# A change to a kernel

A Trainium2 kernel in raw Bass. Each change is traced through the code before it is run; then its result is given, and at the end why.

## The inputs

The reference program's inputs, by name, type and shape:

~~~text
L0_attn_hidden_states: float32 [4, 256, 512]
L0_attn_Wq: float32 [512, 4096]
L0_attn_bq: float32 [4096]
L0_attn_Wk: float32 [512, 4096]
L0_attn_bk: float32 [4096]
L0_attn_Wv: float32 [512, 4096]
L0_attn_bv: float32 [4096]
L0_attn_Wo: float32 [4096, 512]
L0_attn_bo: float32 [512]
L0_attn_gq: float32 [4096]
L0_attn_gk: float32 [4096]
L0_ffn_lora_A: float32 [8, 16, 512]
L0_ffn_lora_B: float32 [8, 512, 16]
L0_ffn_W: float32 [512, 512]
L0_ffn_bias: float32 [512]
L0_ffn_lora_weights: float32 [8]
L0_c: float32 [4, 512]
L0_wmod: float32 [512, 3072]
~~~

## The kernel

This version passes the check below. Parts that the changes do not touch are left out, as marked.

~~~python
import concourse.bass as bass
from concourse import mybir
from concourse.alu_op_type import AluOpType as ALU
from contextlib import ExitStack
F32 = mybir.dt.float32
F32R = mybir.dt.float32r
ACT = mybir.ActivationFunctionType
AX = mybir.AxisListType
B, S, D = 4, 256, 512
H, HD = 32, 128
INNER = H * HD
T = B * S
P = 128
KT = D // P
NT = T // P
QT = S // P
HALF = T // 2
NG = H // 2
UNITS = 2 * B
NU = NG * UNITS
LN_EPS, RMS_EPS = 1e-5, 1e-6
SOFTMAX_SCALE = HD ** -0.5
NR, RANK = 8, 16
LORA_SCALE = 2.0
PARTS = ((0, 0), (0, 1), (1, 0))
SA, CA, GA, SB, CB, GB = range(6)
def after(eng, sem, n):
    if isinstance(n, int) and n <= 0:
        return
    eng.wait_ge(sem, n)
def loop_peeled(eng, n, body):
    body(0)
    with eng.Fori(1, n - 1) as i:
        body(i)
    body(n - 1)
def adaln_block(nc, x, wq, bq, wk, bk, wv, bv, wo, bo, gq, gk, lora_a, lora_b, w_ffn, b_ffn,
                lora_w, c, wmod, out):
    ctx = ExitStack()
    with ctx:
        def sb(name, shape, dt=F32):
            return ctx.enter_context(nc.sbuf_tensor(name, shape, dt))
        def sem(name):
            return ctx.enter_context(nc.semaphore(name))
        qk_dram = nc.dram_tensor("qk_spill", [H, 2, P, T], F32, kind="Internal").ap()
        gate_dram = nc.dram_tensor("gate_rows", [2, B, D], F32, kind="Internal").ap()
        hT = [sb("hT_hi", [P, KT, T], F32R), sb("hT_lo", [P, KT, T], F32R)]
        attn = sb("attn", [P, NT, D])
# ... lines 48 to 67 left out
        mod2 = sb("mod2", [P, 2, KT, B])
        stats = sb("stats", [P, NT, 6])
        mv = sb("mv", [P, NT, 2])
        norm = sb("norm", [P, 4, NT])
# ... lines 72 to 84 left out
        x_sb = qk_raw[:, :, :, :].rearrange("p j w t -> p (j w t)").rearrange("p (n d) -> p n d", n=NT)
        wmod_a = attn[:, :, :].rearrange("p n d -> p (n d)").rearrange("p (k m) -> p k m", k=KT)
        wmod_b = wstage[:, :].rearrange("p (k m) -> p k m", k=KT)
# ... lines 88 to 95 left out
        gates = wstage[:, :].rearrange("p (g b d) -> p g b d", g=2, b=B)
        bias_bc = wo_raw[:, 0, :]
# ... lines 98 to 100 left out
        bank = [ctx.enter_context(nc.psum_tensor(f"bank{i}", [P, 512], F32)) for i in range(8)]
# ... lines 102 to 104 left out
        aux_bank = [bank[6], bank[7]]
        x_in = [sem(f"x_in{i}") for i in range(NT // 2)]
        small_in, mod_in = sem("small_in"), sem("mod_in")
# ... lines 108 to 113 left out
        mod_mm, mod_ready = sem("mod_mm"), sem("mod_ready")
# ... lines 115 to 123 left out
        wv_hi, wv_lo, wo_hi, wo_lo = sem("wv_hi_done"), sem("wv_lo_done"), sem("wo_hi_done"), sem("wo_lo_done")
# ... lines 125 to 130 left out
        v_mm, v_hi, v_lo = sem("v_mm"), sem("v_hi_done"), sem("v_lo_done")
        wo_mm, attn_added = sem("wo_mm"), sem("attn_added")
        ffn_in, ffn_mm, ffn_hi, ffn_lo = sem("ffn_in"), sem("ffn_mm"), sem("ffn_hi"), sem("ffn_lo")
        gate_stored, gate_in, bias_in, x_again = sem("gate_stored"), sem("gate_in"), sem("bias_in"), sem("x_again")
        gate_ready, gate_w_in = sem("gate_ready"), sem("gate_w_in")
        var2, root2, xn2, h2_mm, h2_affine, h2_hi, h2_lo = (
            sem("var2"), sem("root2"), sem("xn2"), sem("h2_mm"), sem("h2_affine"), sem("h2_hi"), sem("h2_lo"))
        hl_mm, hl_hi, hl_lo = sem("hl_mm"), sem("hl_hi"), sem("hl_lo")
        bias_gated, x_biased, out_mm, out_gated, out_ready, stored = (
            sem("bias_gated"), sem("x_biased"), sem("out_mm"), sem("out_gated"), sem("out_ready"), sem("stored"))
        x_tiles = x.rearrange("b (q p) d -> p (b q) d", p=P)
        out_tiles = out.rearrange("b (q p) d -> p (b q) d", p=P)
        wmod_t = wmod.rearrange("(k p) m -> p k m", p=P)
# ... lines 144 to 146 left out
        def at(ap, i):
            if isinstance(i, int):
                return ap[i]
            return ap[bass.ds(i, 1)].rearrange("o ... -> (o ...)") if len(ap.shape) == 1 else drop(ap[bass.ds(i, 1)])
        def drop(ap):
            names = "abcdefg"[:len(ap.shape) - 1]
            return ap.rearrange(f"o {' '.join(names)} -> (o {names[0]}) {' '.join(names[1:])}")
        block = ctx.enter_context(nc.Block())
        @block.sync
        def _(sp):
            for t in range(0, NT, 2):
                sp.dma_start(x_sb[:, t:t + 2, :], x_tiles[:, t:t + 2, :]).then_inc(x_in[t // 2], 16)
            def load_w(h, j):
                for w in range(2):
                    sp.dma_start(w_raw[:, j, w], at(w_t[w], h)).then_inc(w_in[j], 16)
            for j in range(2):
                load_w(j, j)
            def pair_a(g):
                for j in range(2):
                    h = 2 * g + j
                    if not (isinstance(g, int) and g == NG - 1):
                        after(sp, w_lo, 2 * h + 2)
                        load_w(h + 2, j)
                    for w in range(2):
                        after(sp, scaled, 4 * h + 2 * w + 2)
                        sp.dma_start(at(qk_dram, h)[w], qk_raw[:, j, w, :]).then_inc(spilled[j], 16)
            loop_peeled(sp, NG, pair_a)
            after(sp, w_lo, 2 * H)
            sp.dma_start(wmod_b[:, :, :], wmod_t[:, :, SB * D:(CB + 1) * D]).then_inc(mod_in, 16)
            def load_qk(g, j):
                for w in range(2):
                    sp.dma_start(qk_raw[:, j, w, :], at(qk_dram, 2 * g + j)[w]).then_inc(qk_in[j], 16)
            for j in range(2):
                after(sp, spilled[j], 32 * NG)
            for j in range(2):
                load_qk(0, j)
            after(sp, rms_mm, 1)
            sp.dma_start(attn[:, :, :], bo.rearrange("(a b d) -> a b d", a=1, b=1).to_broadcast([P, NT, D])).then_inc(bo_in, 16)
            def pair_b(g):
                last = isinstance(g, int) and g == NG - 1
                if not last:
                    for j in range(2):
                        after(sp, qk_lo, 2 * (2 * g + j) + 2)
                        load_qk(g + 1, j)
            loop_peeled(sp, NG, pair_b)
            after(sp, qk_lo, 2 * (H - 1))
            sp.dma_start(ffn_raw, w_ffn.rearrange("(o p) d -> p o d", p=P)).then_inc(ffn_in, 16)
            after(sp, qk_lo, 2 * H)
            sp.dma_start(lora_a_raw, lora_a.rearrange("n r d -> (n r) d")).then_inc(ffn_in, 16)
            for n in range(NR):
                sp.dma_start(lora_b_raw.rearrange("p (o n r) -> p o n r", n=NR, r=RANK)[:, :, n, :],
                             lora_b[n].rearrange("(o p) r -> p o r", p=P)).then_inc(ffn_in, 16)
            after(sp, wo_lo, NG)
            sp.dma_start(bias_bc, b_ffn.rearrange("(a d) -> a d", a=1).to_broadcast([P, D])).then_inc(bias_in, 16)
            after(sp, ffn_mm, 6)
            for t in range(0, NT, 2):
                sp.dma_start(x_sb[:, t:t + 2, :], x_tiles[:, t:t + 2, :]).then_inc(x_again, 16)
            after(sp, gate_ready, 2)
            sp.dma_start(gate_dram.rearrange("g b d -> b g d"), gate_row[:, :, :]).then_inc(gate_stored, 16)
            sp.wait_ge(gate_stored, 16)
            for g in range(2):
                sp.dma_start(gates[:, g], gate_dram[g].rearrange("(a b) d -> a b d", a=1).to_broadcast([P, B, D])).then_inc(gate_in, 16)
            for t in range(NT):
                after(sp, out_ready, t + 1)
                sp.dma_start(out_tiles[:, t, :], attn[:, t, :]).then_inc(stored, 16)
            sp.wait_ge(stored, 16 * NT)
        @block.gpsimd
        def _(pool):
            nc.gpsimd.memset(ones[:], 1.0).then_inc(ones_ready, 1)
            nc.gpsimd.memset(ident[:], 0.0).then_inc(ident_ready, 1)
            pool.wait_ge(ident_ready, 1)
            nc.gpsimd.affine_select(out=ident[:], in_=ident[:], compare_op=ALU.not_equal, fill=1.0, base=0,
                                    pattern=[[-1, P]], channel_multiplier=1).then_inc(ident_ready, 1)
# ... lines 220 to 231 left out
            def split_lo(dst, raw, hi, done):
                nc.gpsimd.tensor_tensor(dst, raw, hi.bitcast(F32), ALU.subtract).then_inc(done, 1)
            def norm_k(g, j):
                after(pool, qk_in[j], 32 * (g + 1))
                nc.gpsimd.tensor_tensor(qk_raw[:, j, 1, :], qk_raw[:, j, 1, :], rk[:, :], ALU.mult).then_inc(k_normed, 1)
            def lo_qk(g, j):
                for w in range(2):
                    after(pool, qk_hi, 2 * (2 * g + j) + w + 1)
                    split_lo(qks[1][:, j, w, :], qk_raw[:, j, w, :], qks[0][:, j, w, :], qk_lo)
            def lo_wv(g):
                after(pool, wv_hi, g + 1)
                split_lo(wvs[1][:, :, :], wv_raw[:, :, :], wvs[0][:, :, :], wv_lo)
            def lo_wo(g):
                after(pool, wo_hi, g + 1)
                split_lo(wos[1][:, :, :], wo_raw[:, :, :], wos[0][:, :, :], wo_lo)
# ... lines 247 to 252 left out
            def pair_b(g):
                last = isinstance(g, int) and g == NG - 1
                if not last:
                    after(pool, wv_lo, g + 1)
                    pool.dma_start(wv_raw[:, :, :], at(wv_t, g + 1)).then_inc(wv_in, 16)
                    norm_k(g + 1, 0)
                    lo_wv(g + 1)
                    lo_qk(g + 1, 0)
                lo_wo(g)
                if not last:
                    after(pool, wo_lo, g + 1)
                    pool.dma_start(wo_raw[:, :, :], at(wo_t, g + 1)).then_inc(wo_in, 16)
                    norm_k(g + 1, 1)
                    lo_qk(g + 1, 1)
                else:
                    after(pool, mod_ready, 4)
                    for i, m in enumerate((GA, GB)):
                        pool.dma_start(wmod_b[:, :, i * D:(i + 1) * D], wmod_t[:, :, m * D:(m + 1) * D]).then_inc(gate_w_in, 16)
            loop_peeled(pool, NG, pair_b)
            pool.wait_ge(gate_in, 32)
            pool.wait_ge(bias_in, 16)
            for b in range(B):
                after(pool, x_biased, 2 * b - 2)
                nc.gpsimd.tensor_tensor(gb_bias[:, b % 2], gates[:, 1, b], bias_bc, ALU.mult).then_inc(bias_gated, 1)
                pool.wait_ge(bias_gated, b + 1)
                for t in (2 * b, 2 * b + 1):
                    pool.wait_ge(xn2, t + 1)
                    nc.gpsimd.tensor_tensor(x_sb[:, t], x_sb[:, t], gb_bias[:, b % 2], ALU.add).then_inc(x_biased, 1)
        @block.scalar
        def _(act):
# ... lines 283 to 314 left out
            def hi_copy(dst, src, done):
                nc.scalar.activation(dst, src, ACT.Copy).then_inc(done, 1)
            def hi_wv(g):
                after(act, wv_in, 16 * (g + 1))
                after(act, v_mm, 8 * g)
                hi_copy(wvs[0][:, :, :], wv_raw[:, :, :], wv_hi)
            def hi_wo(g):
                after(act, wo_in, 16 * (g + 1))
                after(act, wo_mm, 8 * g)
                hi_copy(wos[0][:, :, :], wo_raw[:, :, :], wo_hi)
# ... lines 325 to 334 left out
            def hi_v(n, s):
                after(act, v_mm, n + 1)
                hi_copy(v[0][:, s, :], aux_bank[s % 2][:, 0:2 * HD], v_hi)
# ... lines 338 to 346 left out
            def hi_pT(u, i):
                after(act, pT_mm, u + 1)
                after(act, o_mm, u - 1)
                hi_copy(pT[0][:, i % 2, :, :], pT_bank[i % 2][:, :].rearrange("p (k q) -> p k q", k=QT), pT_hi)
            def hi_o(u, i, h):
                j, b = divmod(i, B)
                after(act, o_mm, u + 1)
                if b == 0:
                    after(act, vec_now_b, h + 1)
                nc.scalar.activation(oT[0][:, j, b * S:(b + 1) * S], o_bank[i % 2][:, 0:S], ACT.Identity,
                                     bias=vec_now[:, j, 4:5]).then_inc(o_hi, 1)
            hi_wv(0)
            loop_peeled(act, NG, pair_a)
            for s in range(2):
                hi_v(s, s)
            act.wait_ge(rms_var, 1)
            nc.scalar.activation(rms[:, 1, :], rms[:, 0, :], ACT.Sqrt).then_inc(rms_root, 1)
            hi_qk(0, 0, 0)
            for s in range(2, 4):
# ... lines 366 to 375 left out
            def pair_b(g):
                first, last = isinstance(g, int) and g == 0, isinstance(g, int) and g == NG - 1
                for i in range(UNITS):
                    u = UNITS * g + i
                    if not (last and i + 1 >= UNITS):
                        hi_pT(u + 1, (i + 1) % UNITS)
                    if i == 0 and not last:
                        hi_wv(g + 1)
                    if i in (1, 2) and not last:
                        hi_qk(g + 1, 0, i - 1)
                    if i == 4:
                        hi_wo(g)
                    if i in (5, 6) and not last:
                        hi_qk(g + 1, 1, i - 5)
                    if not (last and i + 3 >= UNITS):
                        exp(g, u + 3, (i + 3) % UNITS)
                    hi_o(u, i, 2 * g + i // B)
                    if i >= B and not last:
                        for t in range(2):
                            s = 2 * (i - B) + t
                            hi_v(8 * (g + 1) + s, s)
                    if i >= B and last:
                        for n in (2 * (i - B), 2 * (i - B) + 1):
                            hi_ffn(n)
            def hi_ffn(n):
                if n >= 6:
                    return
                act.wait_ge(ffn_mm, n + 1)
                ps = aux_bank[n % 2]
                if n < 4:
                    hi_copy(ffnT[0][:, n, :], ps[:, :], ffn_hi)
                elif n == 4:
                    hi_copy(aT[0], ps[:, :], ffn_hi)
                else:
                    act.wait_ge(dve_step, 1)
                    nc.scalar.activation(bT[0], ps[:, :], ACT.Copy, scale=lora_coef[:, 1:2]).then_inc(ffn_hi, 1)
            loop_peeled(act, NG, pair_b)
            def root(b):
                act.wait_ge(var2, b + 1)
                nc.scalar.activation(norm[:, 1, 2 * b:2 * b + 2], norm[:, 0, 2 * b:2 * b + 2], ACT.Sqrt).then_inc(root2, 1)
            def affine(b):
                for half in range(2):
                    n = 2 * b + half
                    act.wait_ge(h2_mm, n + 1)
                    after(act, h2_lo, n - 1)
                    for i in range(2):
                        k = 2 * half + i
                        nc.scalar.activation(h2_tmp[:, n % 2, i * S:(i + 1) * S], bank[half][:, i * S:(i + 1) * S],
                                             ACT.Identity, scale=mod2[:, 1, k, b:b + 1],
                                             bias=mod2[:, 0, k, b:b + 1]).then_inc(h2_affine, 1)
                    act.wait_ge(h2_affine, 2 * n + 2)
                    nc.scalar.activation(hT[0][:, 2 * half:2 * half + 2, b * S:(b + 1) * S],
                                         h2_tmp[:, n % 2, :].rearrange("p (k t) -> p k t", k=2), ACT.Copy).then_inc(h2_hi, 1)
            def hi_hl(b):
                act.wait_ge(hl_mm, b + 1)
                hi_copy(hlT[0][:, b * S:(b + 1) * S], bank[2 + b % 2][:, 0:S], hl_hi)
            for b in range(B + 2):
                if b < B:
                    root(b)
                if 1 <= b <= B:
                    affine(b - 1)
                if b >= 2:
                    hi_hl(b - 2)
        @block.vector
        def _(dve):
            steps = [0]
            def link(ins):
                steps[0] += 1
                ins.then_inc(dve_step, 1)
                dve.wait_ge(dve_step, steps[0])
            def newton(y, var, tmp):
                link(nc.vector.tensor_tensor(tmp, y, y, ALU.mult))
                link(nc.vector.tensor_tensor(tmp, tmp, var, ALU.mult))
                link(nc.vector.tensor_scalar(tmp, tmp, -0.5, 1.5, ALU.mult, ALU.add))
                return nc.vector.tensor_tensor(y, y, tmp, ALU.mult)
# ... lines 451 to 474 left out
            def modulation(dst, ps, n):
                cols = ps[:, 0:2 * KT * B].rearrange("p (m k b) -> p m k b", m=2, k=KT)
                dve.wait_ge(mod_mm, n + 1)
                nc.vector.tensor_copy(dst[:, 0], cols[:, 0]).then_inc(mod_ready, 1)
                nc.vector.tensor_scalar(dst[:, 1], cols[:, 1], 1.0, None, ALU.add).then_inc(mod_ready, 1)
# ... lines 480 to 489 left out
            def take_vectors(h, j, done):
                src = vec[:, :, h:h + 1] if isinstance(h, int) else vec[:, :, bass.ds(h, 1)]
                nc.vector.tensor_scalar(vec_now[:, j, :], src.rearrange("p a o -> p (a o)"), 1.0, None, ALU.mult).then_inc(done, 1)
# ... lines 493 to 523 left out
            def lo_v(n, s):
                after(dve, v_hi, n + 1)
                nc.vector.tensor_tensor(v[1][:, s, :], aux_bank[s % 2][:, 0:2 * HD], v[0][:, s, :].bitcast(F32),
                                        ALU.subtract).then_inc(v_lo, 1)
# ... lines 528 to 547 left out
            def maxima(u, i):
                b = i % B
                after(dve, score_mm, u + 1)
                nc.vector.tensor_reduce(rowmax[:, i % 2, :], s_bank[i % 2][:, :].rearrange("p (q s) -> p q s", q=QT),
                                        AX.X, ALU.max).then_inc(max_done, 1)
                after(dve, max_done, u + 1)
                nc.vector.tensor_tensor(negmax[:, i % 2, :], rowmax[:, i % 2, :], qscale[:, 1, QT * b:QT * (b + 1)],
                                        ALU.mult).then_inc(negmax_done, 1)
            def normalise(u, i):
                after(dve, exp_done, QT * (u + 1))
                nc.vector.reciprocal(rowinv[:, i % 2, :], rowsum[:, i % 2, :]).then_inc(inv_done, 1)
                after(dve, inv_done, u + 1)
                for q in range(QT):
                    last = nc.vector.tensor_scalar(prob[:, i % 2, q, :], prob[:, i % 2, q, :], rowinv[:, i % 2, q:q + 1],
                                                   None, ALU.mult)
                last.then_inc(prob_ready, 1)
            def lo_pT(u, i):
                after(dve, pT_hi, u + 1)
                nc.vector.tensor_tensor(pT[1][:, i % 2, :, :], pT_bank[i % 2][:, :].rearrange("p (k q) -> p k q", k=QT),
                                        pT[0][:, i % 2, :, :].bitcast(F32), ALU.subtract).then_inc(pT_lo, 1)
            def lo_o(u, i, h):
                j, b = divmod(i, B)
                after(dve, o_hi, u + 1)
                after(dve, vec_now_b, h + 1)
                nc.vector.scalar_tensor_tensor(out=oT[1][:, j, b * S:(b + 1) * S], in0=o_bank[i % 2][:, 0:S],
                                               scalar=vec_now[:, j, 4:5], in1=oT[0][:, j, b * S:(b + 1) * S].bitcast(F32),
                                               op0=ALU.add, op1=ALU.subtract).then_inc(o_lo, 1)
            def add_attn(g, t):
                after(dve, wo_mm, 8 * g + t + 1)
                nc.vector.tensor_tensor(attn[:, t, :], aux_bank[t % 2][:, :], attn[:, t, :], ALU.add).then_inc(attn_added, 1)
            maxima(0, 0)
            maxima(1, 1)
            modulation(mod2, bank[3], 1)
            normalise(0, 0)
            normalise(1, 1)
            lo_pT(0, 0)
# ... lines 584 to 586 left out
            def pair_b(g):
                first, last = isinstance(g, int) and g == 0, isinstance(g, int) and g == NG - 1
                for i in range(UNITS):
                    u = UNITS * g + i
                    if not (last and i + 1 >= UNITS):
                        lo_pT(u + 1, (i + 1) % UNITS)
                    if not (last and i + 3 >= UNITS):
                        maxima(u + 3, (i + 3) % UNITS)
                    if i < B and not first:
                        for t in (2 * i, 2 * i + 1):
                            add_attn(g - 1, t)
                    if not (last and i + 3 >= UNITS):
                        normalise(u + 3, (i + 3) % UNITS)
                    if i % B == 0:
                        after(dve, o_hi, UNITS * (g - 1) + i + B)
                        take_vectors(2 * g + i // B, i // B, vec_now_b)
                    lo_o(u, i, 2 * g + i // B)
                    if i >= B and not last:
                        for s in (2 * (i - B), 2 * (i - B) + 1):
                            lo_v(8 * (g + 1) + s, s)
                    if i >= B and last:
                        for n in (2 * (i - B), 2 * (i - B) + 1):
                            lo_ffn(n)
            def lo_ffn(n):
                ps = aux_bank[n % 2]
                if n < 6:
                    dve.wait_ge(ffn_hi, n + 1)
                if n < 4:
                    nc.vector.tensor_tensor(ffnT[1][:, n, :], ps[:, :], ffnT[0][:, n, :].bitcast(F32), ALU.subtract).then_inc(ffn_lo, 1)
                elif n == 4:
                    nc.vector.tensor_tensor(aT[1], ps[:, :], aT[0].bitcast(F32), ALU.subtract).then_inc(ffn_lo, 1)
                elif n == 5:
                    nc.vector.scalar_tensor_tensor(out=bT[1], in0=ps[:, :], scalar=lora_coef[:, 1:2], in1=bT[0].bitcast(F32),
                                                   op0=ALU.mult, op1=ALU.subtract).then_inc(ffn_lo, 1)
                else:
                    m = n - 6
                    dve.wait_ge(ffn_mm, n + 1)
                    link(nc.vector.tensor_copy(gate_row[:, m, :], ps[0:B, :]))
                    link(nc.vector.tensor_scalar(gate_sign[:, m, :], gate_row[:, m, :], 0.0, 2.0, ALU.is_ge, ALU.mult))
                    link(nc.vector.tensor_scalar(gate_sign[:, m, :], gate_sign[:, m, :], 1.0, None, ALU.subtract))
                    link(nc.vector.tensor_tensor(gate_row[:, m, :], gate_row[:, m, :], gate_sign[:, m, :], ALU.mult))
                    nc.vector.scalar_tensor_tensor(out=gate_row[:, m, :], in0=gate_row[:, m, :], scalar=0.25,
                                                   in1=gate_sign[:, m, :], op0=ALU.max, op1=ALU.mult).then_inc(gate_ready, 1)
            loop_peeled(dve, NG, pair_b)
            def residual(b):
                for t in (2 * b, 2 * b + 1):
                    add_attn(NG - 1, t)
                    dve.wait_ge(attn_added, 8 * (NG - 1) + t + 1)
                    link(nc.vector.tensor_tensor(attn[:, t, :], attn[:, t, :], gates[:, 0, b, :], ALU.mult))
                    link(nc.vector.tensor_tensor(x_sb[:, t, :], attn[:, t, :], x_sb[:, t, :], ALU.add))
                    link(nc.vector.bn_stats(stats[:, t, :], x_sb[:, t, :]))
                    link(nc.vector.bn_aggr(mv[:, t, :], stats[:, t, :]))
                nc.vector.tensor_scalar(norm[:, 0, 2 * b:2 * b + 2], mv[:, 2 * b:2 * b + 2, 1], LN_EPS, None, ALU.add).then_inc(var2, 1)
            def normed(b):
                two = slice(2 * b, 2 * b + 2)
                dve.wait_ge(root2, b + 1)
                link(nc.vector.reciprocal(norm[:, 2, two], norm[:, 1, two]))
                link(newton(norm[:, 2, two], norm[:, 0, two], norm[:, 3, two]))
                for t in (2 * b, 2 * b + 1):
                    nc.vector.tensor_scalar(attn[:, t, :], x_sb[:, t, :], mv[:, t, 0:1], norm[:, 2, t:t + 1],
                                            ALU.subtract, ALU.mult).then_inc(xn2, 1)
            def lo_h2(b):
                for half in range(2):
                    n = 2 * b + half
                    dve.wait_ge(h2_hi, n + 1)
                    part = (slice(None), slice(2 * half, 2 * half + 2), slice(b * S, (b + 1) * S))
                    nc.vector.tensor_tensor(hT[1][part], h2_tmp[:, n % 2, :].rearrange("p (k t) -> p k t", k=2),
                                            hT[0][part].bitcast(F32), ALU.subtract).then_inc(h2_lo, 1)
            def lo_hl(b):
                dve.wait_ge(hl_hi, b + 1)
                nc.vector.tensor_tensor(hlT[1][:, b * S:(b + 1) * S], bank[2 + b % 2][:, 0:S],
                                        hlT[0][:, b * S:(b + 1) * S].bitcast(F32), ALU.subtract).then_inc(hl_lo, 1)
            def finish(b):
                for t in (2 * b, 2 * b + 1):
                    dve.wait_ge(out_mm, t + 1)
                    nc.vector.tensor_tensor(attn[:, t, :], bank[4 + t % 2][:, :], gates[:, 1, b, :], ALU.mult).then_inc(out_gated, 1)
                    dve.wait_ge(out_gated, t + 1)
                    dve.wait_ge(x_biased, t + 1)
                    nc.vector.tensor_tensor(attn[:, t, :], attn[:, t, :], x_sb[:, t, :], ALU.add).then_inc(out_ready, 1)
            dve.wait_ge(gate_in, 32)
            dve.wait_ge(x_again, 16 * (NT // 2))
            for b in range(B + 3):
                if b < B:
                    residual(b)
                if b >= 1 and b - 1 < B:
                    lo_h2(b - 1)
                if b < B:
                    normed(b)
                if b >= 2 and b - 2 < B:
                    lo_hl(b - 2)
                if b >= 3:
                    finish(b - 3)
        @block.tensor
        def _(pe):
            mm = nc.tensor.matmul
            def product(out_, lhs, rhs, steps):
                n = len(steps) * len(PARTS)
                for i, (k, (a, b)) in enumerate([(k, p) for k in steps for p in PARTS]):
                    last = mm(out_, lhs(a, k), rhs(b, k), start=i == 0, stop=i == n - 1)
                return last
# ... lines 687 to 691 left out
            for i in range(5):
                last = nc.tensor.transpose(bank[2][:, i * H:(i + 1) * H], vec_rows[:, i, :], ident[0:H, 0:H])
            last.then_inc(vec_mm, 1)
            def mod_columns(ps, w):
                for m in range(2 * KT):
                    for k in range(KT):
                        last = mm(ps[:, m * B:(m + 1) * B], w[:, k, m * P:(m + 1) * P], cT[:, k, :],
                                  start=k == 0, stop=k == KT - 1)
                return last
            def x_transposes(n):
                half, k = divmod(n, KT)
                pe.wait_ge(xn_ready, 4 * half + 4)
                for t in range(4):
                    last = nc.tensor.transpose(bank[n][:, t * P:(t + 1) * P], x_sb[:, 4 * half + t, k * P:(k + 1) * P], ident[:])
                last.then_inc(hT_mm, 1)
# ... lines 707 to 732 left out
            def values(g, s):
                n = 8 * g + s
                after(pe, wv_lo, g + 1)
                if s < 2 and isinstance(g, int) and g == 0:
                    pe.wait_ge(scaled, 4 * H)
                elif s >= 2 or (isinstance(g, int) and g == 1):
                    after(pe, v_lo, n - 1)
                else:
                    after(pe, attn_added, 8 * (g - 2) + 6 + s + 1)
                product(aux_bank[s % 2][:, 0:2 * HD], lambda a, k: hT[a][:, k, s * P:(s + 1) * P],
                        lambda b, k: wvs[b][:, k, :], range(KT)).then_inc(v_mm, 1)
# ... lines 744 to 758 left out
            def scores(g, u, i):
                j, b = divmod(i, B)
                if b == 0:
                    after(pe, qk_lo, 2 * (2 * g + j) + 2)
                for q in range(QT):
                    rows = slice(b * S + q * P, b * S + (q + 1) * P)
                    last = product(s_bank[i % 2][:, q * S:(q + 1) * S], lambda a, _: qks[a][:, j, 0, rows],
                                   lambda a, _: qks[a][:, j, 1, b * S:(b + 1) * S], [0])
                last.then_inc(score_mm, 1)
            def transposes(u, i):
                after(pe, prob_ready, u + 1)
                after(pe, pT_lo, u - 1)
                for k in range(QT):
                    for q in range(QT):
                        last = nc.tensor.transpose(pT_bank[i % 2][:, k * S + q * P:k * S + (q + 1) * P],
                                                   prob[:, i % 2, q, k * P:(k + 1) * P], ident[:])
                last.then_inc(pT_mm, 1)
            def weigh(g, u, i):
                j, b = divmod(i, B)
                after(pe, pT_lo, u + 1)
                after(pe, v_lo, 8 * g + 2 * b + 2)
                after(pe, o_lo, u - 1)
                product(o_bank[i % 2][:, 0:S], lambda a, k: v[a][:, 2 * b + k, j * HD:(j + 1) * HD],
                        lambda a, k: pT[a][:, i % 2, k, :], range(QT)).then_inc(o_mm, 1)
            def project(g, t):
                after(pe, wo_lo, g + 1)
                after(pe, o_lo, 8 * g + B + t // 2 + 1)
                if t >= 2:
                    after(pe, attn_added, 8 * g + t - 1)
                elif isinstance(g, int) and g == NG - 1:
                    pe.wait_ge(gate_ready, 2)
                else:
                    after(pe, v_lo, 8 * (g + 1) + 6 + t + 1)
                product(aux_bank[t % 2][:, :], lambda a, j: oT[a][:, j, t * P:(t + 1) * P],
                        lambda a, j: wos[a][:, j, :], range(2)).then_inc(wo_mm, 1)
            def ffn_weights(n):
                ps = aux_bank[n % 2]
                if n == 0:
                    pe.wait_ge(ffn_in, 16 * (2 + NR))
                if n < 2:
                    pe.wait_ge(attn_added, 8 * (NG - 2) + 6 + n + 1)
                elif n < 6:
                    pe.wait_ge(ffn_lo, n - 1)
                else:
                    pe.wait_ge(ffn_lo, n - 1)
                    pe.wait_ge(gate_w_in, 32)
                if n < 6:
                    for i in range(KT):
                        src = (ffn_raw[:, i, n * P:(n + 1) * P] if n < 4 else
                               (lora_a_raw if n == 4 else lora_b_raw)[:, i * P:(i + 1) * P])
                        last = nc.tensor.transpose(ps[:, i * P:(i + 1) * P], src, ident[:])
                else:
                    for k in range(KT):
                        last = mm(ps[0:B, :], cT[:, k, :], wmod_b[:, k, (n - 6) * D:(n - 5) * D],
                                  start=k == 0, stop=k == KT - 1)
                last.then_inc(ffn_mm, 1)
            pe.wait_ge(rk_ready, 2)
            scores(0, 0, 0)
            scores(0, 1, 1)
            pe.wait_ge(mod_in, 32)
            mod_columns(bank[3], wmod_b).then_inc(mod_mm, 1)
            transposes(0, 0)
            scores(0, 2, 2)
            def pair_b(g):
                first, last = isinstance(g, int) and g == 0, isinstance(g, int) and g == NG - 1
                for i in range(UNITS):
                    u = UNITS * g + i
                    if not (last and i + 1 >= UNITS):
                        transposes(u + 1, (i + 1) % UNITS)
                    if not (last and i + 3 >= UNITS):
                        scores(g + (i + 3) // UNITS, u + 3, (i + 3) % UNITS)
                    if i < B and not first:
                        for t in (2 * i, 2 * i + 1):
                            project(g - 1, t)
                    weigh(g, u, i)
                    if i >= B and not last:
                        for s in (2 * (i - B), 2 * (i - B) + 1):
                            values(g + 1, s)
                    if i >= B and last:
                        for n in (2 * (i - B), 2 * (i - B) + 1):
                            ffn_weights(n)
            loop_peeled(pe, NG, pair_b)
            for t in range(2):
                project(NG - 1, t)
            def h2_transposes(b):
                pe.wait_ge(xn2, 2 * b + 2)
                for half in range(2):
                    n = 2 * b + half
                    after(pe, h2_affine, 2 * (n - 2) + 2)
                    for i in range(2):
                        for q in range(QT):
                            k = 2 * half + i
                            last = nc.tensor.transpose(bank[half][:, i * S + q * P:i * S + (q + 1) * P],
                                                       attn[:, 2 * b + q, k * P:(k + 1) * P], ident[:])
                    last.then_inc(h2_mm, 1)
            def lora_down(b):
                pe.wait_ge(h2_lo, 2 * b + 2)
                after(pe, hl_lo, b - 1)
                product(bank[2 + b % 2][:, 0:S], lambda a, k: aT[a][:, k * P:(k + 1) * P],
                        lambda a, k: hT[a][:, k, b * S:(b + 1) * S], range(KT)).then_inc(hl_mm, 1)
            def ffn(b):
                for t in (2 * b, 2 * b + 1):
                    ps = bank[4 + t % 2]
                    after(pe, out_gated, t - 1)
                    rows = slice(t * P, (t + 1) * P)
                    for k in range(KT):
                        for a, c_ in PARTS:
                            mm(ps[:, :], hT[a][:, k, rows], ffnT[c_][:, k, :], start=k == 0 and a == c_, stop=False)
                    pe.wait_ge(hl_lo, b + 1)
                    for i, (a, c_) in enumerate(PARTS):
                        last = mm(ps[:, :], hlT[a][:, rows], bT[c_], start=False, stop=i == len(PARTS) - 1)
                    last.then_inc(out_mm, 1)
            for b in range(B + 2):
                if b + 1 < B:
                    for t in (2 * b + 2, 2 * b + 3):
                        project(NG - 1, t)
                if b < B:
                    h2_transposes(b)
                if 1 <= b <= B:
                    lora_down(b - 1)
                if b >= 2:
                    ffn(b - 2)
_INS = ["L0_attn_hidden_states", "L0_attn_Wq", "L0_attn_bq", "L0_attn_Wk", "L0_attn_bk", "L0_attn_Wv", "L0_attn_bv",
        "L0_attn_Wo", "L0_attn_bo", "L0_attn_gq", "L0_attn_gk", "L0_ffn_lora_A", "L0_ffn_lora_B", "L0_ffn_W",
        "L0_ffn_bias", "L0_ffn_lora_weights", "L0_c", "L0_wmod"]
def kernel(**inputs):
# ... lines 885 to 889 left out
    for name in _INS:
        a = np.ascontiguousarray(inputs[name])
        arrays[f"in_{name}"] = a
        args.append(nc.dram_tensor(f"in_{name}", a.shape, mybir.dt.from_np(a.dtype), kind="ExternalInput").ap())
    args.append(nc.dram_tensor("out_x", (B, S, D), F32, kind="ExternalOutput").ap())
# ... lines 895 to 898 left out
~~~

## The check

Each version is built for the chip and then run in the instruction-level simulator with its race detector on. The run must end, and the outputs must be finite and agree with the reference within bounds. A version can fail by a data race, a semaphore race, a deadlock, NaN or inf, wrong values, a read of memory that it has not written, or a refusal by the build. The simulator fills memory that was never written with NaN and refuses most reads of bytes that still belong to an earlier tile.

## Change 1, to the kernel above

~~~diff
--- before.py
+++ after.py
@@ -24,6 +24,7 @@
 LORA_SCALE = 2.0
 PARTS = ((0, 0), (0, 1), (1, 0))
 SA, CA, GA, SB, CB, GB = range(6)
+LAST_PAIR = {0: (6, 7), 1: (0, 1), 2: (2, 3), 3: (4, 5)}
 def after(eng, sem, n):
     if isinstance(n, int) and n <= 0:
         return
@@ -131,8 +132,11 @@
         v_mm, v_hi, v_lo = sem("v_mm"), sem("v_hi_done"), sem("v_lo_done")
         wo_mm, attn_added = sem("wo_mm"), sem("attn_added")
         ffn_in, ffn_mm, ffn_hi, ffn_lo = sem("ffn_in"), sem("ffn_mm"), sem("ffn_hi"), sem("ffn_lo")
-        gate_stored, gate_in, bias_in, x_again = sem("gate_stored"), sem("gate_in"), sem("bias_in"), sem("x_again")
+        gate_stored, gate_in, bias_in, x_again = (
+            sem("gate_stored"), sem("gate_in"), sem("bias_in"), [sem(f"x_again{i}") for i in range(B)])
+        gate_mm = sem("gate_mm")
         gate_ready, gate_w_in = sem("gate_ready"), sem("gate_w_in")
+        attn_gated, x_under, last_gated, x_done = sem("attn_gated"), sem("x_under"), sem("last_gated"), sem("x_done")
         var2, root2, xn2, h2_mm, h2_affine, h2_hi, h2_lo = (
             sem("var2"), sem("root2"), sem("xn2"), sem("h2_mm"), sem("h2_affine"), sem("h2_hi"), sem("h2_lo"))
         hl_mm, hl_hi, hl_lo = sem("hl_mm"), sem("hl_hi"), sem("hl_lo")
@@ -188,6 +192,10 @@
                     for j in range(2):
                         after(sp, qk_lo, 2 * (2 * g + j) + 2)
                         load_qk(g + 1, j)
+                if isinstance(g, int) and g == 0:
+                    after(sp, mod_ready, 4)
+                    for i, m in enumerate((GA, GB)):
+                        sp.dma_start(wmod_b[:, :, i * D:(i + 1) * D], wmod_t[:, :, m * D:(m + 1) * D]).then_inc(gate_w_in, 16)
             loop_peeled(sp, NG, pair_b)
             after(sp, qk_lo, 2 * (H - 1))
             sp.dma_start(ffn_raw, w_ffn.rearrange("(o p) d -> p o d", p=P)).then_inc(ffn_in, 16)
@@ -196,16 +204,16 @@
             for n in range(NR):
                 sp.dma_start(lora_b_raw.rearrange("p (o n r) -> p o n r", n=NR, r=RANK)[:, :, n, :],
                              lora_b[n].rearrange("(o p) r -> p o r", p=P)).then_inc(ffn_in, 16)
-            after(sp, wo_lo, NG)
-            sp.dma_start(bias_bc, b_ffn.rearrange("(a d) -> a d", a=1).to_broadcast([P, D])).then_inc(bias_in, 16)
-            after(sp, ffn_mm, 6)
-            for t in range(0, NT, 2):
-                sp.dma_start(x_sb[:, t:t + 2, :], x_tiles[:, t:t + 2, :]).then_inc(x_again, 16)
             after(sp, gate_ready, 2)
             sp.dma_start(gate_dram.rearrange("g b d -> b g d"), gate_row[:, :, :]).then_inc(gate_stored, 16)
             sp.wait_ge(gate_stored, 16)
             for g in range(2):
                 sp.dma_start(gates[:, g], gate_dram[g].rearrange("(a b) d -> a b d", a=1).to_broadcast([P, B, D])).then_inc(gate_in, 16)
+            after(sp, ffn_mm, 6)
+            for t in range(0, NT, 2):
+                sp.dma_start(x_sb[:, t:t + 2, :], x_tiles[:, t:t + 2, :]).then_inc(x_again[t // 2], 16)
+            after(sp, wo_lo, NG)
+            sp.dma_start(bias_bc, b_ffn.rearrange("(a d) -> a d", a=1).to_broadcast([P, D])).then_inc(bias_in, 16)
             for t in range(NT):
                 after(sp, out_ready, t + 1)
                 sp.dma_start(out_tiles[:, t, :], attn[:, t, :]).then_inc(stored, 16)
@@ -264,12 +272,14 @@
                     pool.dma_start(wo_raw[:, :, :], at(wo_t, g + 1)).then_inc(wo_in, 16)
                     norm_k(g + 1, 1)
                     lo_qk(g + 1, 1)
-                else:
-                    after(pool, mod_ready, 4)
-                    for i, m in enumerate((GA, GB)):
-                        pool.dma_start(wmod_b[:, :, i * D:(i + 1) * D], wmod_t[:, :, m * D:(m + 1) * D]).then_inc(gate_w_in, 16)
             loop_peeled(pool, NG, pair_b)
             pool.wait_ge(gate_in, 32)
+            for t in range(NT):
+                pool.wait_ge(attn_added, 8 * (NG - 2) + t + 1)
+                pool.wait_ge(x_again[t // 2], 16)
+                nc.gpsimd.tensor_tensor(attn[:, t], attn[:, t], gates[:, 0, t // QT], ALU.mult).then_inc(attn_gated, 1)
+                pool.wait_ge(attn_gated, t + 1)
+                nc.gpsimd.tensor_tensor(attn[:, t], attn[:, t], x_sb[:, t], ALU.add).then_inc(x_under, 1)
             pool.wait_ge(bias_in, 16)
             for b in range(B):
                 after(pool, x_biased, 2 * b - 2)
@@ -355,6 +365,9 @@
                     after(act, vec_now_b, h + 1)
                 nc.scalar.activation(oT[0][:, j, b * S:(b + 1) * S], o_bank[i % 2][:, 0:S], ACT.Identity,
                                      bias=vec_now[:, j, 4:5]).then_inc(o_hi, 1)
+            def root(b):
+                act.wait_ge(var2, b + 1)
+                nc.scalar.activation(norm[:, 1, 2 * b:2 * b + 2], norm[:, 0, 2 * b:2 * b + 2], ACT.Sqrt).then_inc(root2, 1)
             hi_wv(0)
             loop_peeled(act, NG, pair_a)
             for s in range(2):
@@ -394,9 +407,11 @@
                         for t in range(2):
                             s = 2 * (i - B) + t
                             hi_v(8 * (g + 1) + s, s)
-                    if i >= B and last:
-                        for n in (2 * (i - B), 2 * (i - B) + 1):
+                    if last:
+                        for n in LAST_PAIR.get(i, ()):
                             hi_ffn(n)
+                        if i > B + 1:
+                            root(i - B - 2)
             def hi_ffn(n):
                 if n >= 6:
                     return
@@ -410,9 +425,6 @@
                     act.wait_ge(dve_step, 1)
                     nc.scalar.activation(bT[0], ps[:, :], ACT.Copy, scale=lora_coef[:, 1:2]).then_inc(ffn_hi, 1)
             loop_peeled(act, NG, pair_b)
-            def root(b):
-                act.wait_ge(var2, b + 1)
-                nc.scalar.activation(norm[:, 1, 2 * b:2 * b + 2], norm[:, 0, 2 * b:2 * b + 2], ACT.Sqrt).then_inc(root2, 1)
             def affine(b):
                 for half in range(2):
                     n = 2 * b + half
@@ -429,13 +441,13 @@
             def hi_hl(b):
                 act.wait_ge(hl_mm, b + 1)
                 hi_copy(hlT[0][:, b * S:(b + 1) * S], bank[2 + b % 2][:, 0:S], hl_hi)
-            for b in range(B + 2):
-                if b < B:
-                    root(b)
-                if 1 <= b <= B:
-                    affine(b - 1)
-                if b >= 2:
-                    hi_hl(b - 2)
+            root(B - 2)
+            root(B - 1)
+            affine(0)
+            for b in range(B):
+                if b + 1 < B:
+                    affine(b + 1)
+                hi_hl(b)
         @block.vector
         def _(dve):
             steps = [0]
@@ -575,9 +587,28 @@
             def add_attn(g, t):
                 after(dve, wo_mm, 8 * g + t + 1)
                 nc.vector.tensor_tensor(attn[:, t, :], aux_bank[t % 2][:, :], attn[:, t, :], ALU.add).then_inc(attn_added, 1)
+            def residual(b):
+                for t in (2 * b, 2 * b + 1):
+                    dve.wait_ge(wo_mm, 8 * (NG - 1) + t + 1)
+                    dve.wait_ge(x_under, t + 1)
+                    nc.vector.tensor_tensor(x_sb[:, t, :], aux_bank[t % 2][:, :], gates[:, 0, b, :], ALU.mult).then_inc(last_gated, 1)
+                    dve.wait_ge(last_gated, t + 1)
+                    nc.vector.tensor_tensor(x_sb[:, t, :], x_sb[:, t, :], attn[:, t, :], ALU.add).then_inc(x_done, 1)
+                    dve.wait_ge(x_done, t + 1)
+                    link(nc.vector.bn_stats(stats[:, t, :], x_sb[:, t, :]))
+                    last = nc.vector.bn_aggr(mv[:, t, :], stats[:, t, :])
+                link(last)
+                nc.vector.tensor_scalar(norm[:, 0, 2 * b:2 * b + 2], mv[:, 2 * b:2 * b + 2, 1], LN_EPS, None, ALU.add).then_inc(var2, 1)
+            def normed(b):
+                two = slice(2 * b, 2 * b + 2)
+                dve.wait_ge(root2, b + 1)
+                link(nc.vector.reciprocal(norm[:, 2, two], norm[:, 1, two]))
+                link(newton(norm[:, 2, two], norm[:, 0, two], norm[:, 3, two]))
+                for t in (2 * b, 2 * b + 1):
+                    nc.vector.tensor_scalar(attn[:, t, :], x_sb[:, t, :], mv[:, t, 0:1], norm[:, 2, t:t + 1],
+                                            ALU.subtract, ALU.mult).then_inc(xn2, 1)
             maxima(0, 0)
             maxima(1, 1)
-            modulation(mod2, bank[3], 1)
             normalise(0, 0)
             normalise(1, 1)
             lo_pT(0, 0)
@@ -604,9 +635,15 @@
                     if i >= B and not last:
                         for s in (2 * (i - B), 2 * (i - B) + 1):
                             lo_v(8 * (g + 1) + s, s)
-                    if i >= B and last:
-                        for n in (2 * (i - B), 2 * (i - B) + 1):
+                    if first and i == B - 1:
+                        modulation(mod2, aux_bank[0], 1)
+                    if last:
+                        for n in LAST_PAIR.get(i, ()):
                             lo_ffn(n)
+                        if i > B:
+                            residual(i - B - 1)
+                        if i == UNITS - 1:
+                            normed(0)
             def lo_ffn(n):
                 ps = aux_bank[n % 2]
                 if n < 6:
@@ -620,7 +657,7 @@
                                                    op0=ALU.mult, op1=ALU.subtract).then_inc(ffn_lo, 1)
                 else:
                     m = n - 6
-                    dve.wait_ge(ffn_mm, n + 1)
+                    dve.wait_ge(gate_mm, m + 1)
                     link(nc.vector.tensor_copy(gate_row[:, m, :], ps[0:B, :]))
                     link(nc.vector.tensor_scalar(gate_sign[:, m, :], gate_row[:, m, :], 0.0, 2.0, ALU.is_ge, ALU.mult))
                     link(nc.vector.tensor_scalar(gate_sign[:, m, :], gate_sign[:, m, :], 1.0, None, ALU.subtract))
@@ -628,23 +665,6 @@
                     nc.vector.scalar_tensor_tensor(out=gate_row[:, m, :], in0=gate_row[:, m, :], scalar=0.25,
                                                    in1=gate_sign[:, m, :], op0=ALU.max, op1=ALU.mult).then_inc(gate_ready, 1)
             loop_peeled(dve, NG, pair_b)
-            def residual(b):
-                for t in (2 * b, 2 * b + 1):
-                    add_attn(NG - 1, t)
-                    dve.wait_ge(attn_added, 8 * (NG - 1) + t + 1)
-                    link(nc.vector.tensor_tensor(attn[:, t, :], attn[:, t, :], gates[:, 0, b, :], ALU.mult))
-                    link(nc.vector.tensor_tensor(x_sb[:, t, :], attn[:, t, :], x_sb[:, t, :], ALU.add))
-                    link(nc.vector.bn_stats(stats[:, t, :], x_sb[:, t, :]))
-                    link(nc.vector.bn_aggr(mv[:, t, :], stats[:, t, :]))
-                nc.vector.tensor_scalar(norm[:, 0, 2 * b:2 * b + 2], mv[:, 2 * b:2 * b + 2, 1], LN_EPS, None, ALU.add).then_inc(var2, 1)
-            def normed(b):
-                two = slice(2 * b, 2 * b + 2)
-                dve.wait_ge(root2, b + 1)
-                link(nc.vector.reciprocal(norm[:, 2, two], norm[:, 1, two]))
-                link(newton(norm[:, 2, two], norm[:, 0, two], norm[:, 3, two]))
-                for t in (2 * b, 2 * b + 1):
-                    nc.vector.tensor_scalar(attn[:, t, :], x_sb[:, t, :], mv[:, t, 0:1], norm[:, 2, t:t + 1],
-                                            ALU.subtract, ALU.mult).then_inc(xn2, 1)
             def lo_h2(b):
                 for half in range(2):
                     n = 2 * b + half
@@ -663,19 +683,15 @@
                     dve.wait_ge(out_gated, t + 1)
                     dve.wait_ge(x_biased, t + 1)
                     nc.vector.tensor_tensor(attn[:, t, :], attn[:, t, :], x_sb[:, t, :], ALU.add).then_inc(out_ready, 1)
-            dve.wait_ge(gate_in, 32)
-            dve.wait_ge(x_again, 16 * (NT // 2))
-            for b in range(B + 3):
+            residual(B - 1)
+            for b in range(B + 1):
+                if b + 1 < B:
+                    normed(b + 1)
                 if b < B:
-                    residual(b)
-                if b >= 1 and b - 1 < B:
-                    lo_h2(b - 1)
-                if b < B:
-                    normed(b)
-                if b >= 2 and b - 2 < B:
-                    lo_hl(b - 2)
-                if b >= 3:
-                    finish(b - 3)
+                    lo_h2(b)
+                    lo_hl(b)
+                if b >= 1:
+                    finish(b - 1)
         @block.tensor
         def _(pe):
             mm = nc.tensor.matmul
@@ -692,8 +708,8 @@
             for i in range(5):
                 last = nc.tensor.transpose(bank[2][:, i * H:(i + 1) * H], vec_rows[:, i, :], ident[0:H, 0:H])
             last.then_inc(vec_mm, 1)
-            def mod_columns(ps, w):
-                for m in range(2 * KT):
+            def mod_columns(ps, w, tiles=range(2 * KT)):
+                for m in tiles:
                     for k in range(KT):
                         last = mm(ps[:, m * B:(m + 1) * B], w[:, k, m * P:(m + 1) * P], cT[:, k, :],
                                   start=k == 0, stop=k == KT - 1)
@@ -733,6 +749,8 @@
             def values(g, s):
                 n = 8 * g + s
                 after(pe, wv_lo, g + 1)
+                if s == 0 and isinstance(g, int) and g == 1:
+                    pe.wait_ge(mod_ready, 4)
                 if s < 2 and isinstance(g, int) and g == 0:
                     pe.wait_ge(scaled, 4 * H)
                 elif s >= 2 or (isinstance(g, int) and g == 1):
@@ -783,10 +801,18 @@
             def project(g, t):
                 after(pe, wo_lo, g + 1)
                 after(pe, o_lo, 8 * g + B + t // 2 + 1)
-                if t >= 2:
+                if isinstance(g, int) and g == NG - 1:
+                    if t < 2:
+                        pe.wait_ge(ffn_lo, 4 + t + 1)
+                    else:
+                        pe.wait_ge(last_gated, t - 1)
+                elif isinstance(g, int) and g == NG - 2 and t >= 2:
+                    if t < 4:
+                        pe.wait_ge(gate_ready, t - 1)
+                    else:
+                        pe.wait_ge(ffn_lo, t - 3)
+                elif t >= 2:
                     after(pe, attn_added, 8 * g + t - 1)
-                elif isinstance(g, int) and g == NG - 1:
-                    pe.wait_ge(gate_ready, 2)
                 else:
                     after(pe, v_lo, 8 * (g + 1) + 6 + t + 1)
                 product(aux_bank[t % 2][:, :], lambda a, j: oT[a][:, j, t * P:(t + 1) * P],
@@ -795,13 +821,9 @@
                 ps = aux_bank[n % 2]
                 if n == 0:
                     pe.wait_ge(ffn_in, 16 * (2 + NR))
-                if n < 2:
-                    pe.wait_ge(attn_added, 8 * (NG - 2) + 6 + n + 1)
-                elif n < 6:
-                    pe.wait_ge(ffn_lo, n - 1)
-                else:
-                    pe.wait_ge(ffn_lo, n - 1)
+                if n == 6:
                     pe.wait_ge(gate_w_in, 32)
+                pe.wait_ge(attn_added, 8 * (NG - 2) + (n - 6 if n >= 6 else n + 2) + 1)
                 if n < 6:
                     for i in range(KT):
                         src = (ffn_raw[:, i, n * P:(n + 1) * P] if n < 4 else
@@ -811,12 +833,10 @@
                     for k in range(KT):
                         last = mm(ps[0:B, :], cT[:, k, :], wmod_b[:, k, (n - 6) * D:(n - 5) * D],
                                   start=k == 0, stop=k == KT - 1)
-                last.then_inc(ffn_mm, 1)
+                last.then_inc(ffn_mm if n < 6 else gate_mm, 1)
             pe.wait_ge(rk_ready, 2)
             scores(0, 0, 0)
             scores(0, 1, 1)
-            pe.wait_ge(mod_in, 32)
-            mod_columns(bank[3], wmod_b).then_inc(mod_mm, 1)
             transposes(0, 0)
             scores(0, 2, 2)
             def pair_b(g):
@@ -830,15 +850,25 @@
                     if i < B and not first:
                         for t in (2 * i, 2 * i + 1):
                             project(g - 1, t)
+                    if last:
+                        for n in LAST_PAIR.get(i, ()):
+                            ffn_weights(n)
+                    if i < B and first:
+                        if i == 0:
+                            pe.wait_ge(mod_in, 32)
+                            pe.wait_ge(v_lo, 8)
+                        last_mm = mod_columns(aux_bank[0], wmod_b, (2 * i, 2 * i + 1))
+                        if i == B - 1:
+                            last_mm.then_inc(mod_mm, 1)
                     weigh(g, u, i)
                     if i >= B and not last:
                         for s in (2 * (i - B), 2 * (i - B) + 1):
                             values(g + 1, s)
-                    if i >= B and last:
-                        for n in (2 * (i - B), 2 * (i - B) + 1):
-                            ffn_weights(n)
+                    if i > B and last:
+                        for t in (2 * (i - B - 1), 2 * (i - B - 1) + 1):
+                            project(g, t)
             loop_peeled(pe, NG, pair_b)
-            for t in range(2):
+            for t in range(NT - 2, NT):
                 project(NG - 1, t)
             def h2_transposes(b):
                 pe.wait_ge(xn2, 2 * b + 2)
@@ -868,16 +898,14 @@
                     for i, (a, c_) in enumerate(PARTS):
                         last = mm(ps[:, :], hlT[a][:, rows], bT[c_], start=False, stop=i == len(PARTS) - 1)
                     last.then_inc(out_mm, 1)
-            for b in range(B + 2):
+            h2_transposes(0)
+            for b in range(B):
                 if b + 1 < B:
-                    for t in (2 * b + 2, 2 * b + 3):
-                        project(NG - 1, t)
-                if b < B:
-                    h2_transposes(b)
-                if 1 <= b <= B:
-                    lora_down(b - 1)
-                if b >= 2:
-                    ffn(b - 2)
+                    h2_transposes(b + 1)
+                lora_down(b)
+                if b >= 1:
+                    ffn(b - 1)
+            ffn(B - 1)
 _INS = ["L0_attn_hidden_states", "L0_attn_Wq", "L0_attn_bq", "L0_attn_Wk", "L0_attn_bk", "L0_attn_Wv", "L0_attn_bv",
         "L0_attn_Wo", "L0_attn_bo", "L0_attn_gq", "L0_attn_gk", "L0_ffn_lora_A", "L0_ffn_lora_B", "L0_ffn_W",
         "L0_ffn_bias", "L0_ffn_lora_weights", "L0_c", "L0_wmod"]
~~~

### Trace

1. The diff, in order.
- `LAST_PAIR` maps unit i of the last pair to ffn items: 0:(6,7), 1:(0,1), 2:(2,3), 3:(4,5).
- Semaphores: `x_again` becomes four; `gate_mm`, `attn_gated`, `x_under`, `last_gated`, `x_done` are new (eight more in all).
- SP: the gate weight load into `wmod_b` moves from Pool's last pair to SP pair 0. The `gates` round trip now precedes the x reload and the bias load.
- Pool: forms attn*gate + x in `attn` (`x_under`).
- ACT: `root` moves up; hi_ffn and root(0), root(1) run inside the last pair.
- DVE: `residual` reads `aux_bank` directly; `modulation(mod2)` reads `aux_bank[0]` in pair 0.
- PE: modulation columns spread over pair 0, new waits in `project`, `ffn_weights`, `values`; last projections inside the last pair; a new tail.

2. Gate load. SP at g=0 waits `mod_ready` 4, reached after DVE's `modulation(mod2, aux_bank[0], 1)` at i=3 of pair 0. Before it SP waits `qk_lo` 2 and 4 and loads pair 1: `load_qk(1, j)` is issued first, so pair 0 does not depend on the gate load. `mod_mm` 2 comes from PE's last columns, so all reads of the old `wmod_b` are complete. Does anything delay SP into a cycle? PE needs `mod_in` 32, issued before SP's pair_b. It is satisfied independently. `wmod_b` lives in `wstage`; it stayed unused from mod2 to the gate load before too, and the lines allocating aliases are left out. `gates` is also `wstage`: written after `gate_ready` 2, which follows `gate_mm` 2, so the PE reads are finished.

3. `aux_bank[0]` in pair 0. PE waits `v_lo` 8 at i=0: values(0, 0..7) all split, so bank 6 is free, if those values are all issued earlier. v_lo 8 comes from DVE's prologue (partly left out) or pair 0. PE's weigh(0,3) needs v_lo 8, and lo_v in pair 0 for g=0 is only for group 1, so v_lo 8 must arise before pair_b. DVE's left-out prologue lines may hold lo_v of group 0; these precede pair_b and DVE does not need `mod_mm` 2 before i=3. No cycle. Columns: 8 tiles of B=4 columns = 32 columns of bank 6. Each tile's k=0 start clears bits on the bank, but each tile finishes its four k before the next, and data stay. No other bank-6 write falls between: `project` is skipped in first, values(1, 0) is at i=4 after `mod_ready` 4. DVE issues modulation at i=3 after lo_o(3), which needs weigh(3) on PE; PE issued the columns at i=3 before weigh(3). Closed. Values s=1 goes to bank 7. values(1,0) for g=1 also has `v_lo` n-1=7: fine. With g=1: is it an int? loop_peeled's body(0) calls values(g+1=1), an int. Good.

4. `modulation` was dropped from DVE's prologue; `bank[3]` no longer used there. Its waits on `mod_mm` 2 appear in order (n=1). `mod_mm` 1 belongs to the first modulation. First-use of mod2: affine, after. Closed.

5. PE last pair, NG-1=15, i from 0 to 7. Bank order for even/odd parity. At i=0: project(14, 0), (14, 1): wait `v_lo` 8*15+6+t+1=127, 128, i.e. group 15's values are all split. Then ffn_weights(6), (7): banks 0 and 1 of aux, wait `attn_added` 8*14+0+1=113 and 114. add_attn(14, t) raises 8*14+t+1, so 113 is t=0. `gate_w_in` 32 early. Matches. project(14,2) at i=1: `gate_ready` 1; t=3: 2. DVE's lo_ffn(6) reads bank 6 and ends in gate_ready; the `tensor_copy` is linked, so gate_ready implies bank read. ffn_weights(0), (1) at i=1: `attn_added` 112+2+1=115, 116. project(14,4): `ffn_lo` 1; 5: 2. ffn 2: 117; project(14,6): t-3=3; ffn 4: 119, 5: 120. project(15,0): `ffn_lo` 5; 1: 6. t≥2: `last_gated` t-1. All bank reuses are covered by the DVE reader; the ACT reader hi_ffn is covered since lo_ffn waits `ffn_hi`.

6. Symbolic g: NG-2=14 is in the Fori of loop_peeled (1..14), where bodies take symbolic g and call project(g-1), up to g=13. project(14) is called with g-1=14, int, from body(15). Good.

7. ffn_mm indices: n<6 increments in order 0..5, hi_ffn waits n+1; `ffn_in` wait at n=0. When is ffn_in issued? SP waits `qk_lo` 2*(H-1)=62 then 64. Pool's lo_qk(15, 1) is in pair_b(14), before the last pair's needs. `ffn_raw` presumably aliases qk_raw; its release there is as before: qk_raw[0] after 62. Does `lora_a_raw`'s target hold? unchanged. ffn_weights(0) now earlier, at i=1, after SP's loads. No cycle: qk_lo 64 depends on Pool in pair 14 and ACT hi_qk(15,1) at i=5,6 of pair 14.

8. DVE order in the last pair. i=0: lo_pT, maxima(123), add_attn(14,0),(14,1), normalise, take_vectors, lo_o(120), lo_ffn 6 and 7. PE i=0: transposes, scores, project 0, 1, ffn 6, 7, weigh. project(14,1) needs only v_lo. ffn6 needs add 113: DVE add_attn precedes lo_o. Fine. i=1: project 2 needs gate_ready 1 from DVE i=0, after lo_o(120), whose weigh was issued earlier. DVE at i=1: lo_pT(122) needs PE transposes(122) issued before project. ACT at i=0: hi_pT, exp, hi_o(120), hi_ffn(6/7) returns. i=1: hi_ffn(0), after hi_o(121), which needs weigh(121), issued after ffn 0,1. Fine. i=2: project(14,4) needs ffn_lo 1 by DVE end of i=1. PE project precedes weigh(122), no cycle.

9. residual. DVE i=5 runs residual(0): needs `wo_mm` 121, 122 and `x_under` 1, 2. PE at i=5: transposes, scores (i+3≥8 skipped), weigh(125), project(15,0),(15,1). o_lo wait 8*15+4+0+1=125, lo_o(124) at DVE i=4. Good. PE i=6: transposes(127) waits prob_ready 128: normalise(127) is at DVE i=4 (u+3). Good; weigh(126), project 2: o_lo 126 = lo_o(125), DVE i=5 before residual(0); `last_gated` 1 from residual(0). PE i=7: t=4,5: o_lo 127, lo_o(126) at DVE i=6, before residual(1). After loop t=6,7: o_lo 128. residual(2) at i=7 needs wo_mm 125,126; these wait last_gated 3, 4 from residual(1). Good; residual(3) after loop.

10. normed(0) at i=7 waits `root2` 1. ACT: root(0) at i=6, waits var2 1 from DVE residual(0) at i=5. ACT i=6 before root: hi_pT(127), hi_o(126). DVE i=6 lo_pT(127) needs hi_pT issued before. ACT i=7: hi_o(127), root(1) waiting var2 2 (DVE i=6). DVE i=7: lo_o(127) needs hi_o(127): ACT issues it before root(1), and root(0) needs only DVE i=5. No cycle. ACT hi_o(127) needs weigh(127), PE i=7, behind project(2),(3) of i=6, needing last_gated 1, 2 at DVE i=5. Closed.

11. x_under chain: Pool after pair_b, gate_in 32, `attn_added` 8*14+t+1, `x_again`. SP: gate_ready 2 (DVE i=0), gates, `ffn_mm` 6 (PE i=3), x loads. ffn reads of qk_raw finished: ffn_mm 6 implies transposes 0..5 in order. Are the gates' reader buffers free? step 2. Pool finishes lo_wo(15), requiring wo_hi 16, at ACT hi_wo(15) at i=4 of the last pair. hi_wo needs `wo_mm` 8*15=120: project(14,7) at PE i=3. Pool's lo_wo writes `wos[1]`; PE project(15) waits wo_lo 16. Then x_under. No cycle: nothing at DVE before i=5 needs Pool there.

12. Does wo_hi/ACT i=4 depend on Pool x_under? No. `x_sb` writes: residual overwrites x_sb[t] in place after Pool's add (x_under t+1) read it. SP's x load of the tile ended, transitive by Pool. `attn[t]` read by DVE after x_under. normed writes attn[t], after reading x_sb; its own earlier attn read waited by x_done. `x_biased`: Pool's x_sb += waits `xn2` t+1, after normed's read. bn_stats reads of x_sb are linked. Good. Does gpsimd touch PSUM? Only attn, gates, x_sb.

13. `link` in residual: steps count. dve_step static values; link inside the last, unrolled body is fine. But `residual` links `bn_aggr` only for the second t: `link(last)` increments after; first t's aggr is unlinked, followed by wo_mm waits. Is mv[2b] ready at `tensor_scalar`? The first aggr is followed by several waited instructions on the in-order DVE; `link(last)` waits the second aggr's completion. Does that order the first for a race detector? VectorE's queue is strict FIFO, and a later completed instruction on it follows earlier ones; `normalise` in the passing code likewise signals only on its last of two writes. Also normed's scalar reads mv[:, t, 0:1] behind root2. Closed by FIFO.

14. `hi_ffn(5)` waits `dve_step` 1: a monotone count, with lora_coef earlier. lo_ffn 6's links now precede, no matter.

15. Semaphore races: `x_again[t//2]` has one DMA each. `gate_w_in` has two DMAs by SP, waited at the total 32. `bias_in` single. `ffn_in` total 160. `bias_bc` in wo_raw[:,0]: SP waits wo_lo 16, which follows wo_hi too. gb_bias alias unseen but timing after gate_in as before; its first use now follows x_under.

16. Bank hazards in the tail. `h2_transposes` writes bank[0], bank[1] with h2_affine; lora_down bank[2],[3]; ffn bank[4],[5]. Banks 0 to 5 are s_bank, pT_bank, o_bank (assignment left out). Previously PE's h2_transposes(0) waited xn2 2, after the whole pair loop on DVE. Now xn2 2 comes at DVE i=7 after lo_o(127), and all scores' readers (maxima i≤4, exp) finished: normalise waits exp_done 128. pT's readers: lo_pT(127) at i=6 waited hi; weigh(127) waits pT_lo. o: hi_o and lo_o(127) precede normed on DVE. All readers of banks 0 to 5 precede xn2 2, by DVE's waits and FIFO. PE had done those long before h2_mm. Good.

17. Tail order. PE: h2T(0), h2T(1), lora_down(0), h2T(2), lora_down(1), ffn(0), h2T(3), lora_down(2), ffn(1), lora_down(3), ffn(2), ffn(3). DVE: residual(3), normed(1), lo_h2(0), lo_hl(0), normed(2), lo_h2(1), lo_hl(1), finish(0), normed(3), lo_h2(2), lo_hl(2), finish(1)... ACT: root(2), root(3), affine(0), affine(1), hi_hl(0), affine(2), hi_hl(1), affine(3), hi_hl(2), hi_hl(3). root(3) needs residual(3); PE has issued project 6, 7 before h2T(0): fine. affine(1) half 0, n=2: waits h2_mm 3 (h2T(1), needing xn2 4 from normed(1), root2 2) and `h2_lo` 1 (lo_h2(0)). lo_h2(0) needs h2_hi 2. Does lo_hl(0) block? It needs hi_hl(0), behind affine(1), which needs h2_lo 2 from lo_h2(0), done. h2T(1) n=2 waits h2_affine 2, fine. lora_down(0) on PE is behind h2T(1), satisfied. affine(2), n=4: h2_mm 5, PE h2T(2) after lora_down(0), needing xn2 6: normed(2) after lo_hl(0), which needs hi_hl(0), before affine(2). h2_lo 3, 4 by lo_h2(1). lo_hl(1): hi_hl(1) follows affine(2), needs h2T(2) and lo_h2(1), done; lora_down(1) needs h2_lo 4. finish(0): out_mm 1, 2 from ffn(0), hl_lo 1. normed(3) follows finish(0); PE h2T(3) follows ffn(0), good. ffn(1) t=2: out_gated 1. affine(3) then h2_lo 5, 6 from lo_h2(2), after normed(3): good. lora_down(2) hl_lo 1.

18. finish needs x_biased t+1: Pool waits xn2 and its gb_bias rotation, `x_biased` 2b-2. Does ffn's `attn` overwrite conflict? finish(0) writes attn[0], [1] after h2T(0) read them, via out_mm. Stats/mv columns per t. `norm` per b columns. Closed.

19. PE-side subtlety: oT slot reuse. project(15) reads oT[j] columns b; nothing writes those columns after. project(14, t) at last pair i=0..3 reads columns of b=t//2; hi_o(120+i) writes oT[0][:,0,b=i], needing weigh(120+i), issued after project(14,2i),(2i+1). PE completes matmuls in order, closed as before; j=1 at i≥4, after all. Columns of mod in pair 0 also sit before weigh, harmless.

20. ACT table and `norm` root(0) mid-pair: Sqrt among exp, cost only. `var2` 1 is after link. Vector scalar_tensor forms unchanged; residual's first `tensor_tensor` has one PSUM input, legal. `aux_bank[t%2]` reuse by project(15, t+2) after last_gated t+1: t≥2 waits last_gated t-1, i.e. tile t-2 gated. Correct.

21. Prologue lines 707 to 732 and 584 to 586 are unseen; whether cT, mod_in's early use or semaphores differ is not guessed. Semaphore total: roughly 8 more on under a hundred, below the 256 on the core, of which some are reserved.

22. Weighing: every reused bank and buffer traced has a closing wait, and no wait cycle appeared. The riskiest new access is PE's modulation columns in `aux_bank[0]`, closed by `pe.wait_ge(v_lo, 8)` before and `pe.wait_ge(mod_ready, 4)` in `values`; next is the in-place `x_sb` residual, closed by `x_under`. The forecast is a pass, with residual doubt over the unlinked first `bn_aggr` and the unseen aliases.

Verdict before the run: it passes the check (chance of passing: 77 in 100).

### Result

The version passed the check.

## Why change 1 passed

A near version deadlocked:

~~~text
DeadlockException: Deadlock detected!
simulate(): machine quiescent with 18 timeline(s) still parked — deadlock:
  core 0 I-1160: parked on SemWait { wait: SyncWait { sync_type: semaphore, id: 192, ant_name: Some("h2_mm"), wait_mode: sem_ge_imm, wait_value: Some(7), wait_reg: None }, receive_overhead_ns: 4 }
  core 0 I-2179: parked on SemWait { wait: SyncWait { sync_type: semaphore, id: 190, ant_name: Some("root2"), wait_mode: sem_ge_imm, wait_value: Some(4), wait_reg: None }, receive_overhead_ns: 7 }
[cut]
~~~

From that version to this one:

~~~diff
--- before.py
+++ after.py
@@ -442,4 +442,5 @@
                 act.wait_ge(hl_mm, b + 1)
                 hi_copy(hlT[0][:, b * S:(b + 1) * S], bank[2 + b % 2][:, 0:S], hl_hi)
+            root(B - 2)
             root(B - 1)
             affine(0)
~~~

The delicate place is the split of the four `root` calls. In the last pair `if i > B + 1:` gives `root(i - B - 2)` only for i = 6 and 7, so root(0) and root(1). Units stop at 7, so the tail must supply both `root(B - 2)` and `root(B - 1)`. With them `root2` reaches 4, one per `normed`, whose wait is `dve.wait_ge(root2, b + 1)`.

The near version lacks `root(B - 2)`, the single added line. Its `root2` ends at 3. normed(2), which waits for 3, is let through by root(3)'s increment, though root(2) never wrote its columns. normed(3) waits for 4 for ever: that is the parked `root2` 4. Without normed(3), `xn2` stops at 6 and h2_transposes(3), which waits for 8, never runs. affine(3) then waits for `h2_mm` 7 (n = 6), the other parked wait.

The rule comes from the code: each `wait_ge` count needs increments that add up to it. The message confirms the two stuck counts. Whether normed(2)'s stale columns would also spoil values is not shown, and the near version on a chip is not run.

The trace in hindsight. The forecast was right. Step 17 decided it: it lists root(2), root(3) ahead of affine(0) on ACT and finds no cycle in the tail. It recounts only `root2` 2 and never sets 3 and 4 against the four `root` calls, the count the near version breaks.

Step 16 is false in a number: "normalise waits exp_done 128". The wait is `QT * (u + 1)` with QT = 2, so 256 for u = 127; the ordering still holds. Step 8's "project(14,1) needs only v_lo" leaves out the `wo_lo` 15 and `o_lo` 117 waits at the head of `project`, both met by earlier work. Step 20's "Sqrt among exp" is false too: the last pair issues its last `exp` at i = 4, and root(0) comes at i = 6.

Step 21's "under a hundred" is a guess over left-out declarations. Steps 3, 7 and 16 lean on unseen prologue, alias or bank lines. The pass settles step 22's doubts, the unlinked first `bn_aggr` and the aliases, for the simulator only.

To carry over. When a change moves some calls of a counted step into an earlier loop and leaves the rest in a tail, list the indices each part issues and check that the total reaches the highest count waited for. A skipped index can let one waiter through on another's increment and park the last one.
